# A change to a kernel

A Trainium2 kernel in raw Bass for eight cores. Each change is traced through the code before it is run; then its result is given, and at the end why.

## The inputs

From the reference program:

~~~python
kernel_name = 'mk_adaln_d1_jaxref_r4_1b4b87'
~~~

The reference program's inputs, by name, type and shape, before any split over the cores:

~~~text
L0_attn_x: float32 [8, 512, 512]
L0_attn_Wk: float32 [512, 512]
L0_attn_Wv: float32 [512, 512]
L0_attn_Wr: float32 [512, 512]
L0_attn_Wo: float32 [512, 512]
L0_attn_time_decay: float32 [16, 32]
L0_attn_time_first: float32 [16, 32]
L0_ffn_w_gate_up: float32 [4096, 512]
L0_ffn_w_proj: float32 [512, 2048]
L0_c: float32 [8, 512]
L0_wmod: float32 [512, 3072]
~~~

## The kernel

This version passes the check below. Parts that the changes do not touch are left out, as marked.

~~~python
import math
from contextlib import ExitStack
import concourse.bass as bass
from concourse import mybir
F32 = mybir.dt.float32
F32R = mybir.dt.float32r
BF16 = mybir.dt.bfloat16
ALU = mybir.AluOpType
ACT = mybir.ActivationFunctionType
CORES = 8
P = 128
T = 512
D = 512
HID = 2048
KD = D // P
TT = T // P
HALF = T // 2
GROUP = 64
NJ = HID // P
BLOCK = 1024
PIECE = 512
N_MOD = 6 * KD
RING_MOD = 4
RING_RAW = 3
RING_GU = 6
RING_Q = 5
RING_SCALE = 3
RING_HID = 3
LN_EPS = 1e-5
DEN_EPS = 1e-6
W_MIN, W_MAX = math.exp(-10.0), math.exp(10.0)
RMS_EPS = 2.0 ** -23
SCALE_MIN = 1.0011717677116394e-08
SA = tuple(2 * k for k in range(KD))
CA = tuple(2 * k + 1 for k in range(KD))
GA, SB, CB, GB = (tuple(range(2 * KD + n * KD, 3 * KD + n * KD)) for n in range(4))
SHARED_MODS = SB + CB[:2] + GB
VECTOR_CB = CB[2:]
LATE_COLUMNS = (2, 3)
BLOCKS = [("gu", 0), ("gu", 1)]
for i in range(NJ // 2 - 1):
    BLOCKS += [("gu", 2 * i + 2), ("proj", i), ("gu", 2 * i + 3)]
BLOCKS += [("proj", NJ // 2 - 1)]
POSITION = {blk: q for q, blk in enumerate(BLOCKS)}
N_BLOCKS = len(BLOCKS)
ATTN_BLOCKS = 5
PIECES = 3
LATE_BLOCKS = range(3, ATTN_BLOCKS)
POOL_SIGNS = [0, 2, 3, 4] + [q for q in range(ATTN_BLOCKS, N_BLOCKS) if BLOCKS[q][0] == "proj"]
VECTOR_SIGNS = [q for q in range(N_BLOCKS) if q not in POOL_SIGNS]
STEPS_BEFORE = 2 * (ATTN_BLOCKS + 1) + 1
GB_BESIDE = {10: GB[:2], 12: GB[2:]}
POOL_OUT = (1, 2)
VECTOR_OUT = (0, 3)
KVR_PARTS = [(c, ws) for c in (0, 1) for ws in (slice(0, 1), slice(1, 3))] + [(c, slice(0, 3)) for c in range(2, KD)]
FIRST_PRODUCTS = []
for k in range(KD):
    FIRST_PRODUCTS += [(0, 0, k, (0, 1, 2)), (0, 1, k, (0,))]
    if k > 0:
        FIRST_PRODUCTS += [(1, 0, k - 1, (0, 1, 2))]
FIRST_PRODUCTS += [(1, 0, KD - 1, (0, 1, 2))] + [(0, 1, k, (w,)) for w in (1, 2) for k in range(KD)]
T1_BANKS = (0, 1, 2, 7)
KVR_BANKS = ((3, 4, 5), (0, 1, 2))
Y_BANKS = (3, 4, 5, 6)
BCAST_BANK = 6
MEAN_BANK = 7
T2_BANKS = ((0, 1), (2, 3))
UP_BANKS = (4, 5, 6)
HOLD_BANKS = (6, 2)
WARM_UP, WARM_UP_AGAIN, HOLD_ROWS, HOLD_HALF = 90, 12, 48, 18
def attn_ffn_block(nc, x, c_row, wmod_t, w_kvr, w_o, blocks, decay_in, first_in, out):
    x_v = x.rearrange("(t p) d -> t p d", p=P)
    out_v = out.rearrange("(t p) d -> t p d", p=P)
    wmod_v = wmod_t.rearrange("(i n) p d -> i p n d", n=2)
    with ExitStack() as ctx:
        def sem(name):
            return ctx.enter_context(nc.semaphore(name))
        def keep(name, shape, dt, stack=ctx):
            return stack.enter_context(nc.sbuf_tensor(name, shape, dt))
        bank = [ctx.enter_context(nc.psum_tensor(f"bank{n}", [P, PIECE], F32)) for n in range(8)]
        with ExitStack() as early:
            kvr_hi = keep("kvr_hi", [P, KD, 3, KD, P], F32R, early)
            kvr_raw = keep("kvr_raw", [P, KD, 3, KD, P], F32, early)
        with ExitStack() as early:
            keep("kvr_hi_again", [P, KD, 3, KD, P], F32, early)
            kvr_lo = keep("kvr_lo", [P, KD, 3, KD, P], F32R, early)
        wq_proj = keep("wq_proj", [P, NJ // 2, 2, PIECE], F32R)
        h2 = keep("h2", [P, 2, KD, T], F32R)
        wo_hi = keep("wo_hi", [P, KD, D], F32R)
# ... lines 90 to 117 left out
        raw = keep("raw", [P, RING_RAW, BLOCK], F32)
        q_abs = keep("q_abs", [P, RING_Q, BLOCK], BF16)
        q_sign = keep("q_sign", [P, RING_Q, BLOCK], BF16)
        q_scale = keep("q_scale", [P, RING_SCALE, BLOCK], BF16)
        q_mask = keep("q_mask", [P, BLOCK], BF16)
# ... lines 123 to 174 left out
        h2f_ready = sem("h2f_ready")
        h2f_late_ready = sem("h2f_late_ready")
        h2_hi_ready = sem("h2_hi_ready")
        h2_lo_ready = sem("h2_lo_ready")
        kvr_hi_ready = sem("kvr_hi_ready")
        rv_hi_ready = sem("rv_hi_ready")
        kvr_lo_ready = sem("kvr_lo_ready")
        kvr_filled = sem("kvr_filled")
        exp_ready = sem("exp_ready")
        er_ready = sem("er_ready")
        clip_done = sem("clip_done")
        first_done = sem("first_done")
        den_done = sem("den_done")
        er1_ready = sem("er1_ready")
        wv_ready = sem("wv_ready")
        num_done = sem("num_done")
        prod_done = sem("prod_done")
        rec_done = sem("rec_done")
        rwf_ready = sem("rwf_ready")
        rw_hi_ready = sem("rw_hi_ready")
        rw_lo_ready = sem("rw_lo_ready")
        last_hid_lo_ready = sem("last_hid_lo_ready")
        last_ssq_ready = sem("last_ssq_ready")
        last_ready = sem("last_ready")
        last_lo_ready = sem("last_lo_ready")
        wo_scaled = sem("wo_scaled")
        wo_hi_ready = sem("wo_hi_ready")
        wo_lo_ready = sem("wo_lo_ready")
        y_filled = sem("y_filled")
        x2_ready = sem("x2_ready")
        abs_ready = sem("abs_ready")
        sign_ready = sem("sign_ready")
        mean_filled = sem("mean_filled")
        mean_read = sem("mean_read")
        scale_ready = sem("scale_ready")
        rest_ready = sem("rest_ready")
        mask_ready = sem("mask_ready")
        value_ready = sem("value_ready")
        masked = sem("masked")
        pool_wq_ready = sem("pool_wq_ready")
        vector_wq_ready = sem("vector_wq_ready")
        up_filled = sem("up_filled")
        silu_ready = sem("silu_ready")
        hid_ready = sem("hid_ready")
        hi_ready = sem("hi_ready")
        lo_ready = sem("lo_ready")
        sq_ready = sem("sq_ready")
        ssq_ready = sem("ssq_ready")
        down_done = sem("down_done")
        ssq_filled = sem("ssq_filled")
        ms_ready = sem("ms_ready")
        inv_ready = sem("inv_ready")
        out_filled = sem("out_filled")
        out_scaled = sem("out_scaled")
        out_rooted = sem("out_rooted")
        vector_out_ready = sem("vector_out_ready")
        pool_out_ready = sem("pool_out_ready")
        def gu_place(j):
            return (j + 2) % RING_GU
        def wait_wq(engine, q):
            if q in POOL_SIGNS:
                engine.wait_ge(pool_wq_ready, POOL_SIGNS.index(q) + 1)
            else:
                engine.wait_ge(vector_wq_ready, VECTOR_SIGNS.index(q) + 1)
        def wait_kvr_hi(engine, n):
            if n == 1:
                engine.wait_ge(rv_hi_ready, 1)
            else:
                engine.wait_ge(kvr_hi_ready, n + 1 if n == 0 else n)
        def quantized_place(engine, q):
            kind, n = BLOCKS[q]
            if kind == "gu":
                if n >= RING_GU:
                    engine.wait_ge(up_filled, 2 * (n - RING_GU) + 2)
                return wq_gu[:, gu_place(n)].rearrange("p k g n -> p (k g n)")
            engine.wait_ge(kvr_filled, 3 * KD)
            return wq_proj[:, n].rearrange("p a n -> p (a n)")
        def beside(j, first, count):
            return range(min(first + PIECES * max(j - 1, 0), count), min(first + PIECES * j, count))
        def pieces_beside(j):
            return beside(j, 2 * ATTN_BLOCKS, 2 * N_BLOCKS)
        def late_column(k):
            return stage[:, k - LATE_COLUMNS[0], 0:HALF]
        def columns_2_bank(n, k):
            return bank[T2_BANKS[n][k // 2]][:, (k % 2) * HALF:(k % 2 + 1) * HALF]
        def half_of(rows, k, n):
            return rows[:, k, n * HALF:(n + 1) * HALF]
        block = ctx.enter_context(nc.Block())
        @block.sync
        def _(sp):
            def load_wmod(i):
                if i >= RING_MOD:
                    last = 2 * (i - RING_MOD) + 1
                    if last in SHARED_MODS:
                        sp.wait_ge(mod_sums, SHARED_MODS.index(last) + 1)
                    else:
                        sp.wait_ge(mod_done, last + 1)
                sp.dma_start(wmod_sb[:, i % RING_MOD], wmod_v[i]).then_inc(wmod_in[i % RING_MOD], 16)
            def load_kvr(n):
                c, ws = KVR_PARTS[n]
                sp.dma_start(kvr_raw[:, c, ws], w_kvr[c][:, ws]).then_inc(kvr_in[n], 16)
            def load_raw(q):
                if q >= RING_RAW:
                    sp.wait_ge(sign_ready, q - RING_RAW + 1)
                sp.dma_start(raw[:, q % RING_RAW], blocks[q]).then_inc(raw_in[q % RING_RAW], 16)
            for t in range(TT):
# ... lines 281 to 303 left out
            load_wmod(9)
            for q in range(3, N_BLOCKS):
                load_raw(q)
                if q == ATTN_BLOCKS + 2:
                    load_wmod(10)
                    load_wmod(11)
# ... lines 310 to 316 left out
        def _(pe):
            def mean_of_groups(q, piece):
                pe.wait_ge(abs_ready, q + 1)
                if 2 * q + piece > 0:
                    pe.wait_ge(mean_read, 2 * q + piece)
                nc.tensor.matmul(bank[MEAN_BANK][:], group_mean[:], q_abs[:, q % RING_Q, piece * PIECE:(piece + 1) * PIECE],
                                 start=True, stop=True).then_inc(mean_filled, 1)
            def broadcast_gate(n, into):
                pe.wait_ge(diag_ready, (n + 1) * KD)
                for k in range(KD):
                    mm = nc.tensor.matmul(bank[into][:, k * P:(k + 1) * P], ones[:], diag[:, k, :],
                                          start=True, stop=True)
                mm.then_inc(bcast_filled, 1)
            def kvr_part(c, w):
                return [n for n, (cn, ws) in enumerate(KVR_PARTS) if cn == c and ws.start <= w < ws.stop][0]
            def first_kvr_tiles():
                for hp, wp, k, ws in FIRST_PRODUCTS:
                    for w in ws:
                        if (wp, w) == (0, 0):
                            if hp == 0:
                                pe.wait_ge(h_hi_ready, k + 1)
                            elif k < 2:
                                pe.wait_ge(h_lo_ready, k + 1)
                            else:
                                pe.wait_ge(h_lo_late_ready, k - 1)
                        if hp == 0 and k == 0 and w < 2:
                            if wp:
                                pe.wait_ge(kvr_lo_ready, kvr_part(0, w) + 1)
                            else:
                                wait_kvr_hi(pe, kvr_part(0, w))
                        last_one = (hp, wp, k) == ((1, 0, KD - 1) if w == 0 else (0, 1, KD - 1))
                        mm = nc.tensor.matmul(bank[KVR_BANKS[0][w]][:], (kvr_hi, kvr_lo)[wp][:, 0, w, k, :], h[:, hp, k, :],
                                              start=(hp, wp, k) == (0, 0, 0), stop=last_one)
                        if last_one:
                            mm.then_inc(kvr_filled, 1)
            def kvr_tile(c, w):
                into = bank[KVR_BANKS[c % 2][w]]
                products = ((0, 0), (1, 0), (0, 1)) if c == 1 else ((0, 0), (0, 1), (1, 0))
                for hp, wp in products:
                    if hp == 0 and w == KVR_PARTS[kvr_part(c, w)][1].start:
                        if wp:
                            pe.wait_ge(kvr_lo_ready, kvr_part(c, w) + 1)
                        else:
                            wait_kvr_hi(pe, kvr_part(c, w))
                    for k in range(KD):
                        if c == 1 and (hp, wp, k) == (0, 0, 0):
                            pe.wait_ge(hf_late_ready if w == 2 else hf_ready, 1 if w == 2 else w + 1)
                        first_one, last_one = (hp, wp, k) == (0, 0, 0), (hp, wp) == products[-1] and k == KD - 1
                        mm = nc.tensor.matmul(into[:], (kvr_hi, kvr_lo)[wp][:, c, w, k, :], h[:, hp, k, :],
                                              start=first_one, stop=last_one)
                mm.then_inc(kvr_filled, 1)
            def project(t, c):
                for rp, op in ((0, 0), (1, 0), (0, 1)):
                    mm = nc.tensor.matmul(bank[Y_BANKS[t]][:], rw[:, rp, c, t * P:(t + 1) * P], (wo_hi, wo_lo)[op][:, c, :],
                                          start=(c == 0 and rp == 0 and op == 0), stop=(c == KD - 1 and op == 1))
                if c == KD - 1:
                    mm.then_inc(y_filled, 1)
            def rows_2(n):
                for t in (0, 1):
                    pe.wait_ge(xn_ready, TT + 2 * n + t + 1)
                    for k in range(KD):
                        into = bank[T2_BANKS[n][k // 2]]
                        col = (k % 2) * HALF + t * P
                        mm = nc.tensor.transpose(into[:, col:col + P], xn2[:, 2 * n + t, k * P:(k + 1) * P], ident[:])
                        if t == 1:
                            mm.then_inc(t2_filled, 1)
            def up_tile(n, amid=()):
                j, g = divmod(n, 2)
                wait_wq(pe, POSITION["gu", j])
                if n >= 3:
                    pe.wait_ge(hid_ready if (n - 3) % 2 else silu_ready, (n - 3) // 2 + 1)
                for part in range(2):
                    for k in range(KD):
# ... lines 390 to 395 left out
            def first_tiles(half, part):
                tokens = slice(half * HALF, (half + 1) * HALF)
                for k in range(KD):
                    pe.wait_ge((h2_hi_ready, h2_lo_ready)[part], half * KD + k + 1)
                    if half == 0 and part == 0 and k == 0:
                        wait_wq(pe, POSITION["gu", 0])
                    for g in range(2):
                        mm = nc.tensor.matmul(bank[UP_BANKS[g]][:, tokens], wq_gu[:, gu_place(0), k, g, :],
                                              h2[:, part, k, tokens], start=(part == 0 and k == 0),
                                              stop=(part == 1 and k == KD - 1))
                        if half == 1 and part == 1 and k == KD - 1:
                            mm.then_inc(up_filled, 1)
            def down_tile(j, t):
                for part in range(2):
                    mm = nc.tensor.matmul(bank[t][:], hid_s[:, j % RING_HID, part, t * P:(t + 1) * P],
                                          wq_proj[:, j // 2, j % 2, :],
                                          start=(j == 0 and part == 0), stop=(j == NJ - 1 and part == 1))
                return mm
            def wait_down(j):
                wait_wq(pe, POSITION["proj", j // 2])
                pe.wait_ge(lo_ready, j + 1)
            def hold_clock(count, into):
                for _ in range(count):
                    nc.tensor.matmul(bank[into][:, 0:P], group_mean[:], group_mean[:], start=True, stop=True)
# ... lines 420 to 445 left out
            for c in range(KD):
# ... lines 447 to 449 left out
                if c < KD - 1:
                    pe.wait_ge(rw_lo_ready, c + 1)
                else:
                    pe.wait_ge(last_lo_ready, 1)
                for t in range(TT):
# ... lines 455 to 470 left out
            for j in range(NJ):
                pieces = [divmod(p, 2) for p in pieces_beside(j)]
                sooner = 1 if j < 2 else 0
                if j > 0:
                    up_tile(2 * j, pieces[:sooner])
# ... lines 476 to 481 left out
                if j >= 2:
# ... lines 483 to 488 left out
                    mm.then_inc(down_done, 1)
                else:
                    for q, piece in pieces[2:3]:
                        mean_of_groups(q, piece)
            pe.wait_ge(mean_read, 2 * N_BLOCKS)
            broadcast_gate(1, MEAN_BANK)
            wait_down(NJ - 2)
# ... lines 496 to 507 left out
        def _(act):
            def magnitude(q):
                act.wait_ge(raw_in[q % RING_RAW], (q // RING_RAW + 1) * 16)
                if q >= RING_Q:
                    wait_wq(act, q - RING_Q)
                nc.scalar.activation(q_abs[:, q % RING_Q, :], raw[:, q % RING_RAW], ACT.Abs).then_inc(abs_ready, 1)
            def sign_of(q):
                nc.scalar.activation(q_sign[:, q % RING_Q, :], raw[:, q % RING_RAW], ACT.Sign).then_inc(sign_ready, 1)
            def abs_and_sign(q):
                magnitude(q)
                sign_of(q)
            def take_mean(q, piece):
                act.wait_ge(mean_filled, 2 * q + piece + 1)
                if q >= RING_SCALE and piece == 0:
                    act.wait_ge(value_ready, q - RING_SCALE + 1)
                nc.scalar.activation(q_scale[:, q % RING_SCALE, piece * PIECE:(piece + 1) * PIECE], bank[MEAN_BANK][:],
                                     ACT.Copy).then_inc(mean_read, 1)
            def split_hi(n):
                c, ws = KVR_PARTS[n]
                act.wait_ge(kvr_in[n], 16)
                nc.scalar.activation(kvr_hi[:, c, ws], kvr_raw[:, c, ws], ACT.Copy).then_inc(kvr_hi_ready, 1)
            def take_gate(n, rows, into):
                act.wait_ge(bcast_filled, n + 1)
                nc.scalar.activation(rows[:], bank[into][:], ACT.Copy).then_inc(bcast_read, 1)
# ... lines 532 to 534 left out
            def columns_hi(k):
                act.wait_ge(t1_filled, k + 1)
                act.wait_ge(mod_done, 2 * k + 2)
                nc.scalar.activation(h[:, 0, k, :], bank[T1_BANKS[k]][:], ACT.Identity, scale=mod[:, CA[k]:CA[k] + 1],
                                     bias=mod[:, SA[k]:SA[k] + 1]).then_inc(h_hi_ready, 1)
            def columns(k):
                nc.scalar.activation(stage[:, k % 2, :], bank[T1_BANKS[k]][:], ACT.Identity, scale=mod[:, CA[k]:CA[k] + 1],
                                     bias=mod[:, SA[k]:SA[k] + 1]).then_inc(hf_ready, 1)
# ... lines 543 to 556 left out
            def exp_k(c):
                act.wait_ge(kvr_filled, 3 * c + 1)
                if c >= 2:
                    act.wait_ge(wv_ready, c - 1)
                nc.scalar.activation(kw[:, c % 2, :], bank[KVR_BANKS[c % 2][0]][:], ACT.Exp).then_inc(exp_ready, 1)
            def exp_r(c):
                act.wait_ge(kvr_filled, 3 * c + 2)
                if c >= 2:
                    act.wait_ge(prod_done, c - 1)
                e = er[:, c % 2, :]
                nc.scalar.activation(e, bank[KVR_BANKS[c % 2][1]][:], ACT.Exp, scale=-1.0).then_inc(er_ready, 1)
                act.wait_ge(er_ready, c + 1)
                nc.scalar.activation(e, e, ACT.Copy, bias=1.0).then_inc(er1_ready, 1)
            def split_rw_hi(c):
                if c < KD - 1:
                    act.wait_ge(rwf_ready, c + 1)
                else:
                    act.wait_ge(last_ready, 1)
                nc.scalar.activation(rw[:, 0, c, :], stage[:, c % 2, :], ACT.Copy).then_inc(rw_hi_ready, 1)
            def split_wo_hi(k):
                act.wait_ge(wo_scaled, k + 1)
                nc.scalar.activation(wo_hi[:, k, :], wo_raw[:, k, :], ACT.Copy).then_inc(wo_hi_ready, 1)
            def sum_products(n):
                act.wait_ge(mod_products, SHARED_MODS.index(n) + 1)
                w = wmod_sb[:, n // 2 % RING_MOD, n % 2, :]
                nc.scalar.activation(w, w, ACT.Copy, accum_out=mod[:, n:n + 1]).then_inc(mod_sums, 1)
            def diagonals(n, cols):
                act.wait_ge(gate_step, 4 * n + 4)
                if n > 0:
                    act.wait_ge(bcast_filled, n)
                for k in range(KD):
                    nc.scalar.activation(diag[:, k, :], ident[:], ACT.Copy,
                                         scale=mod[:, cols[k]:cols[k] + 1]).then_inc(diag_ready, 1)
# ... lines 590 to 629 left out
            sum_products(CB[1])
            act.wait_ge(mod_sums, SHARED_MODS.index(CB[1]) + 1)
            nc.scalar.activation(mod[:, CB[0]:CB[1] + 1], mod[:, CB[0]:CB[1] + 1], ACT.Copy, bias=1.0).then_inc(cb_ready, 1)
            sign_of(5)
            def columns_2(n, k, out, done):
                act.wait_ge(t2_filled, n * KD + 2 * (k // 2) + 2)
                if k < 2:
                    act.wait_ge(cb_ready, 1)
                else:
                    act.wait_ge(mod_done, GA[-1] + 1 + len(VECTOR_CB))
                nc.scalar.activation(out, columns_2_bank(n, k), ACT.Identity, scale=mod[:, CB[k]:CB[k] + 1],
                                     bias=mod[:, SB[k]:SB[k] + 1]).then_inc(done, 1)
            for n in range(2):
                for k in range(KD):
                    if n > 0 and k == LATE_COLUMNS[0]:
                        act.wait_ge(h2f_late_ready, len(LATE_COLUMNS))
                    columns_2(n, k, half_of(h2[:, 0], k, n), h2_hi_ready)
                    if n > 0 and k not in LATE_COLUMNS:
                        act.wait_ge(h2_lo_ready, k + 1)
                        columns_2(n, k, h2f[:, k, :], h2f_ready)
# ... lines 650 to 654 left out
            def split_hid(j):
                act.wait_ge(hid_ready, j + 1)
                if j >= RING_HID:
                    act.wait_ge(down_done, j - RING_HID + 1)
                nc.scalar.activation(hid_s[:, j % RING_HID, 0, :], hid[:, j % 2, :], ACT.Copy).then_inc(hi_ready, 1)
            def square(j):
                if j >= 3:
                    act.wait_ge(ssq_ready, j - 2)
                nc.scalar.activation(ssq[:] if j == 0 else hid_sq[:, j % 2, :], hid[:, j % 2, :],
                                     ACT.Square).then_inc(sq_ready, 1)
            def weight_step(u):
                (sign_of if u % 2 else magnitude)(u // 2)
            for j in range(NJ):
                pieces = [divmod(p, 2) for p in pieces_beside(j)]
                steps = list(beside(j, STEPS_BEFORE, 2 * N_BLOCKS))
                if j == 1:
                    take_mean(*pieces[0])
# ... lines 672 to 675 left out
                if j == 0:
                    take_mean(4, 1)
                    magnitude(6)
                for q, piece in pieces[0:1] if j > 1 else ():
                    take_mean(q, piece)
                for u in steps[0:1]:
# ... lines 682 to 704 left out
        def _(dve):
# ... lines 706 to 711 left out
            def row_stats(s, rows):
                nc.vector.bn_stats(ln_st[:, s, :], rows).then_inc(ln_stats, 1)
            def variance(lo, hi):
                dve.wait_ge(ln_stats, hi)
                for s in range(lo, hi):
                    nc.vector.bn_aggr(ln_mv[:, s, :], ln_st[:, s, :]).then_inc(ln_step, 1)
                dve.wait_ge(ln_step, hi)
                nc.vector.tensor_scalar(ln_ve[:, lo:hi], ln_mv[:, lo:hi, 1], LN_EPS, None, ALU.add).then_inc(ln_var, 1)
            def normalize(s, dst, rows):
                nc.vector.tensor_scalar(dst, rows, ln_mv[:, s, 0:1], rstd[:, s:s + 1],
                                        ALU.subtract, ALU.mult).then_inc(xn_ready, 1)
            def modulation(n, start=0.0):
                dve.wait_ge(wmod_in[n // 2 % RING_MOD], (n // 2 // RING_MOD + 1) * 16)
                w = wmod_sb[:, n // 2 % RING_MOD, n % 2, :]
                nc.vector.tensor_tensor_reduce(w, w, c_silu[:], 1.0, start, ALU.mult, ALU.add,
                                               mod[:, n:n + 1]).then_inc(mod_done, 1)
            def clamp(n, cols):
                gate, s = mod[:, cols[0]:cols[-1] + 1], sign[:, n, :]
                nc.vector.tensor_scalar(s, gate, 0.0, 2.0, ALU.is_ge, ALU.mult).then_inc(gate_step, 1)
                dve.wait_ge(gate_step, 4 * n + 1)
                nc.vector.tensor_scalar(s, s, -1.0, None, ALU.add).then_inc(gate_step, 1)
                dve.wait_ge(gate_step, 4 * n + 2)
                nc.vector.tensor_tensor(gate, gate, s, ALU.mult).then_inc(gate_step, 1)
                dve.wait_ge(gate_step, 4 * n + 3)
                nc.vector.scalar_tensor_tensor(out=gate, in0=gate, scalar=0.25, in1=s, op0=ALU.max,
                                               op1=ALU.mult).then_inc(gate_step, 1)
            def clamp_scale(q):
                s = q_scale[:, q % RING_SCALE, :]
                dve.wait_ge(mean_read, 2 * q + 2)
                nc.vector.tensor_scalar(s, s, SCALE_MIN, None, ALU.max).then_inc(scale_ready, 1)
            def rest(q):
                s = q_scale[:, q % RING_SCALE, :]
                dve.wait_ge(scale_ready, q + 1)
                nc.vector.tensor_tensor(s, s, q_abs[:, q % RING_Q, :], ALU.subtract).then_inc(rest_ready, 1)
            def edge(q):
                dve.wait_ge(rest_ready, q + 1)
                nc.vector.tensor_tensor(q_mask[:], q_scale[:, q % RING_SCALE, :], q_abs[:, q % RING_Q, :],
                                        ALU.is_lt).then_inc(mask_ready, 1)
            def value(q):
                a = q_abs[:, q % RING_Q, :]
                dve.wait_ge(rest_ready, q + 1)
                nc.vector.tensor_tensor(a, a, q_scale[:, q % RING_SCALE, :], ALU.add).then_inc(value_ready, 1)
            def mask(q):
                a = q_abs[:, q % RING_Q, :]
                dve.wait_ge(mask_ready, q + 1)
                dve.wait_ge(value_ready, q + 1)
                nc.vector.tensor_tensor(a, a, q_mask[:], ALU.mult).then_inc(masked, 1)
            def signed(q):
                dst = quantized_place(dve, q)
                dve.wait_ge(masked, q + 1)
                dve.wait_ge(sign_ready, q + 1)
                nc.vector.tensor_tensor(dst, q_abs[:, q % RING_Q, :], q_sign[:, q % RING_Q, :],
                                        ALU.mult).then_inc(vector_wq_ready, 1)
            def begin(q):
                clamp_scale(q)
                mask(q - 1)
            def finish(q):
                rest(q)
                if q - 1 in VECTOR_SIGNS:
                    signed(q - 1)
                edge(q)
                value(q)
            for t in range(TT):
                dve.wait_ge(x_in[t], 16)
                row_stats(t, xs[:, t])
            variance(0, TT)
            dve.wait_ge(silu_c, 1)
            modulation(SA[0])
            modulation(CA[0], 1.0)
            dve.wait_ge(ln_rstd, 1)
            for t in range(TT):
                normalize(t, xn1[:, t, :], xs[:, t, :])
            for k in range(1, KD):
                modulation(SA[k])
                modulation(CA[k], 1.0)
                if k == 1:
                    c, ws = KVR_PARTS[1]
                    dve.wait_ge(kvr_in[1], 16)
                    nc.vector.tensor_copy(kvr_hi[:, c, ws], kvr_raw[:, c, ws]).then_inc(rv_hi_ready, 1)
            k = 2
            dve.wait_ge(h_hi_ready, k + 1)
            dve.wait_ge(h_lo_ready, 1)
            nc.vector.tensor_scalar(stage[:, k % 2, :], bank[T1_BANKS[k]][:], mod[:, CA[k]:CA[k] + 1],
                                    mod[:, SA[k]:SA[k] + 1], ALU.mult, ALU.add).then_inc(hf_late_ready, 1)
            for k in (2, 3):
                if k == 2:
                    dve.wait_ge(hf_late_ready, 1)
                else:
                    dve.wait_ge(hf_ready, 3)
                nc.vector.tensor_tensor(h[:, 1, k, :], stage[:, k % 2, :], h[:, 0, k, :].bitcast(F32),
                                        ALU.subtract).then_inc(h_lo_late_ready, 1)
            for n in GA:
                modulation(n)
            dve.wait_ge(decay_ready, 2)
            def weights_and_den(c):
                k_w = kw[:, c % 2, :]
                dve.wait_ge(exp_ready, c + 1)
                nc.vector.tensor_scalar(k_w, k_w, W_MIN, W_MAX, ALU.max, ALU.min).then_inc(clip_done, 1)
                dve.wait_ge(clip_done, c + 1)
                nc.vector.tensor_tensor(k_w[:, 0:1], k_w[:, 0:1], first[:, c:c + 1], ALU.mult).then_inc(first_done, 1)
                dve.wait_ge(first_done, c + 1)
                if c >= 2:
                    dve.wait_ge(rwf_ready, c - 1)
                nc.vector.tensor_tensor_scan(den[:, c % 2, :], decay[:, c:c + 1].to_broadcast([P, T]), k_w, 0.0,
                                             ALU.mult, ALU.add).then_inc(den_done, 1)
            def denominator(c):
                d = den[:, c % 2, :]
                dve.wait_ge(er1_ready, c + 1)
                dve.wait_ge(den_done, c + 1)
                nc.vector.scalar_tensor_tensor(out=d, in0=d, scalar=DEN_EPS, in1=er[:, c % 2, :], op0=ALU.add,
                                               op1=ALU.mult).then_inc(prod_done, 1)
                dve.wait_ge(prod_done, c + 1)
                nc.vector.reciprocal(d, d).then_inc(rec_done, 1)
            def numerator(c):
                dve.wait_ge(kvr_filled, 3 * c + 3)
                nc.vector.tensor_tensor(wv[:], bank[KVR_BANKS[c % 2][2]][:], kw[:, c % 2, :], ALU.mult).then_inc(wv_ready, 1)
                dve.wait_ge(wv_ready, c + 1)
                nc.vector.tensor_tensor_scan(num[:, c % 2, :], decay[:, c:c + 1].to_broadcast([P, T]), wv[:], 0.0,
                                             ALU.mult, ALU.add).then_inc(num_done, 1)
            for c in range(KD):
                weights_and_den(c)
                denominator(c)
                numerator(c)
                if c == 0:
                    clamp(0, GA)
                if c == 1:
                    clamp_scale(0)
                    rest(0)
                    edge(0)
                    value(0)
                    mask(0)
            c = KD - 1
            dve.wait_ge(rec_done, KD)
            dve.wait_ge(num_done, KD)
            dve.wait_ge(rw_lo_ready, KD - 2)
            nc.vector.tensor_tensor(stage[:, c % 2, :], num[:, c % 2, :], den[:, c % 2, :], ALU.mult).then_inc(last_ready, 1)
            modulation(VECTOR_CB[0], 1.0)
            dve.wait_ge(rw_hi_ready, KD)
            nc.vector.tensor_tensor(rw[:, 1, c, :], stage[:, c % 2, :], rw[:, 0, c, :].bitcast(F32),
                                    ALU.subtract).then_inc(last_lo_ready, 1)
            def residual(t):
                dve.wait_ge(y_filled, t + 1)
                nc.vector.tensor_tensor(xs[:, t], bank[Y_BANKS[t]][:], xs[:, t], ALU.add).then_inc(x2_ready, 1)
            def stats_2(t):
                dve.wait_ge(x2_ready, t + 1)
                row_stats(TT + t, xs[:, t])
            def normalize_half(n):
                dve.wait_ge(ln_rstd, 2 + n)
                for t in (2 * n, 2 * n + 1):
                    normalize(TT + t, xn2[:, t, :], xs[:, t, :])
            modulation(VECTOR_CB[1], 1.0)
            clamp_scale(1)
            residual(0)
            residual(1)
            stats_2(0)
            stats_2(1)
            variance(TT, TT + 2)
            residual(2)
            rest(1)
            normalize_half(0)
            residual(3)
            stats_2(2)
            stats_2(3)
            variance(TT + 2, 2 * TT)
            edge(1)
            normalize_half(1)
            value(1)
            for k in LATE_COLUMNS:
                dve.wait_ge(t2_filled, 2 * KD)
                dve.wait_ge(mod_sums, SHARED_MODS.index(SB[k]) + 1)
                dve.wait_ge(mod_done, GA[-1] + 1 + len(VECTOR_CB))
                nc.vector.tensor_scalar(late_column(k), columns_2_bank(1, k), mod[:, CB[k]:CB[k] + 1],
                                        mod[:, SB[k]:SB[k] + 1], ALU.mult, ALU.add).then_inc(h2f_late_ready, 1)
            for q in range(2, LATE_BLOCKS[0]):
                begin(q)
                finish(q)
            for j in range(NJ):
                late = LATE_BLOCKS[j:j + 1]
                for q in late:
                    begin(q)
                if j == NJ - 2:
                    mask(N_BLOCKS - 1)
                dve.wait_ge(up_filled, 2 * j + 2)
                dve.wait_ge(silu_ready, j + 1)
                if j >= 2:
                    dve.wait_ge(lo_ready, j - 1)
                    dve.wait_ge(sq_ready, j - 1)
                nc.vector.tensor_tensor(hid[:, j % 2, :], bank[UP_BANKS[(2 * j + 1) % 3]][:], sg[:, j % 2, :],
                                        ALU.mult).then_inc(hid_ready, 1)
                for q in late:
                    finish(q)
                for p in pieces_beside(j):
                    if p % 2:
                        begin(p // 2)
                        finish(p // 2)
                if j == NJ - 2:
                    dve.wait_ge(mod_sums, len(SHARED_MODS))
                    clamp(1, GB)
            def add_last_squares(n):
                dve.wait_ge(sq_ready, NJ - 1 + n)
                nc.vector.tensor_tensor(ssq[:], ssq[:], hid_sq[:, (NJ - 2 + n) % 2, :], ALU.add).then_inc(last_ssq_ready, 1)
            dve.wait_ge(ssq_ready, NJ - 3)
            add_last_squares(0)
            j = NJ - 1
            dve.wait_ge(hi_ready, j + 1)
            nc.vector.tensor_tensor(hid_s[:, j % RING_HID, 1, :], hid[:, j % 2, :],
                                    hid_s[:, j % RING_HID, 0, :].bitcast(F32), ALU.subtract).then_inc(last_hid_lo_ready, 1)
            dve.wait_ge(last_ssq_ready, 1)
            add_last_squares(1)
            def scale_out(t):
                dve.wait_ge(out_filled, t + 1)
                nc.vector.tensor_tensor(xn2[:, t, :], bank[t][:], gb_rows[:], ALU.mult).then_inc(out_scaled, 1)
            def add_residual(t):
                dve.wait_ge(inv_ready, 1)
                dve.wait_ge(out_scaled, t + 1)
                nc.vector.scalar_tensor_tensor(out=xs[:, t], in0=xn2[:, t, :], scalar=inv[:, t:t + 1], in1=xs[:, t],
                                               op0=ALU.mult, op1=ALU.add).then_inc(vector_out_ready, 1)
            dve.wait_ge(bcast_read, 2)
            for t in range(TT):
                scale_out(t)
                if t == 0:
                    dve.wait_ge(ssq_filled, 1)
                    nc.vector.tensor_scalar(ms[:], bank[MEAN_BANK][:, 0:TT], 1.0 / HID, RMS_EPS,
                                            ALU.mult, ALU.add).then_inc(ms_ready, 1)
                if t - 1 in VECTOR_OUT:
                    add_residual(t - 1)
            add_residual(TT - 1)
        @block.gpsimd
        def _(pool):
            nc.gpsimd.memset(ident[:], 0.0).then_inc(ident_zero, 1)
            pool.wait_ge(ident_zero, 1)
            nc.gpsimd.affine_select(out=ident[:], in_=ident[:], compare_op=ALU.not_equal, fill=1.0, base=0,
                                    pattern=[[-1, P]], channel_multiplier=1).then_inc(consts, 1)
            def root(call, lo, hi):
                pool.wait_ge(ln_var, call + 1)
                nc.gpsimd.tensor_tensor(rstd[:, lo:hi], ln_ve[:, lo:hi], minus_half[:, 0:hi - lo],
                                        ALU.pow).then_inc(ln_rstd, 1)
            def split_lo(n):
                c, ws = KVR_PARTS[n]
                wait_kvr_hi(pool, n)
                nc.gpsimd.tensor_tensor(kvr_lo[:, c, ws], kvr_raw[:, c, ws], kvr_hi[:, c, ws].bitcast(F32),
                                        ALU.subtract).then_inc(kvr_lo_ready, 1)
            def quantized(q):
                dst = quantized_place(pool, q)
                pool.wait_ge(masked, q + 1)
                pool.wait_ge(sign_ready, q + 1)
                nc.gpsimd.tensor_tensor(dst, q_abs[:, q % RING_Q, :], q_sign[:, q % RING_Q, :],
                                        ALU.mult).then_inc(pool_wq_ready, 1)
            pool.wait_ge(consts, 5)
            root(0, 0, TT)
            split_lo(0)
            for k in (0, 1):
                pool.wait_ge(hf_ready, k + 1)
                nc.gpsimd.tensor_tensor(h[:, 1, k, :], stage[:, k % 2, :], h[:, 0, k, :].bitcast(F32),
                                        ALU.subtract).then_inc(h_lo_ready, 1)
            def quotient(c):
                pool.wait_ge(rec_done, c + 1)
                pool.wait_ge(num_done, c + 1)
                if c >= 2:
                    pool.wait_ge(rw_hi_ready, c - 1)
                nc.gpsimd.tensor_tensor(stage[:, c % 2, :], num[:, c % 2, :], den[:, c % 2, :],
                                        ALU.mult).then_inc(rwf_ready, 1)
            def split_rw_lo(c):
                pool.wait_ge(rw_hi_ready, c + 1)
                nc.gpsimd.tensor_tensor(rw[:, 1, c, :], stage[:, c % 2, :], rw[:, 0, c, :].bitcast(F32),
                                        ALU.subtract).then_inc(rw_lo_ready, 1)
            def mod_product(n):
                pool.wait_ge(wmod_in[n // 2 % RING_MOD], (n // 2 // RING_MOD + 1) * 16)
                w = wmod_sb[:, n // 2 % RING_MOD, n % 2, :]
                nc.gpsimd.tensor_tensor(w, w, c_silu[:], ALU.mult).then_inc(mod_products, 1)
            for n in range(1, 4):
                split_lo(n)
            mod_product(SB[0])
            mod_product(SB[1])
            split_lo(4)
            quotient(0)
            split_lo(5)
            pool.wait_ge(wo_in, 16)
            pool.wait_ge(bcast_read, 1)
            for k in range(KD):
                nc.gpsimd.tensor_tensor(wo_raw[:, k, :], wo_raw[:, k, :], ga_rows[:], ALU.mult).then_inc(wo_scaled, 1)
            split_rw_lo(0)
            quotient(1)
            def split_wo_lo(k):
                pool.wait_ge(wo_hi_ready, k + 1)
                nc.gpsimd.tensor_tensor(wo_lo[:, k, :], wo_raw[:, k, :], wo_hi[:, k, :].bitcast(F32),
                                        ALU.subtract).then_inc(wo_lo_ready, 1)
            split_wo_lo(0)
            split_rw_lo(1)
            split_wo_lo(1)
            quotient(2)
            split_wo_lo(2)
            split_rw_lo(2)
            split_wo_lo(3)
            quantized(0)
            for n in SB[2:] + CB[:2]:
                mod_product(n)
            root(1, TT, TT + 2)
            root(2, TT + 2, 2 * TT)
            for n in range(2):
                for k in range(KD):
                    if n > 0 and k in LATE_COLUMNS:
                        column = late_column(k)
                        pool.wait_ge(h2f_late_ready, k - LATE_COLUMNS[0] + 1)
                        pool.wait_ge(h2_hi_ready, n * KD + k + 1)
                    else:
                        column = h2f[:, k, :]
                        pool.wait_ge(h2f_ready, n * KD + k + 1)
                    nc.gpsimd.tensor_tensor(half_of(h2[:, 1], k, n), column, half_of(h2[:, 0], k, n).bitcast(F32),
                                            ALU.subtract).then_inc(h2_lo_ready, 1)
            def add_squares(j):
                pool.wait_ge(sq_ready, j + 1)
                if j > 1:
                    pool.wait_ge(ssq_ready, j - 1)
                nc.gpsimd.tensor_tensor(ssq[:], ssq[:], hid_sq[:, j % 2, :], ALU.add).then_inc(ssq_ready, 1)
            def split_hid_lo(j):
                pool.wait_ge(hi_ready, j + 1)
                nc.gpsimd.tensor_tensor(hid_s[:, j % RING_HID, 1, :], hid[:, j % 2, :],
                                        hid_s[:, j % RING_HID, 0, :].bitcast(F32), ALU.subtract).then_inc(lo_ready, 1)
            def masked_before(j):
                if j == 0:
                    return range(LATE_BLOCKS[0] - 1, LATE_BLOCKS[0])
                if j == 1:
                    return LATE_BLOCKS
                return [p // 2 - 1 for p in pieces_beside(j - 1) if p % 2 and p // 2 > ATTN_BLOCKS]
            for j in range(NJ):
                if j > 0:
                    split_hid_lo(j - 1)
                for q in masked_before(j):
                    if q in POOL_SIGNS:
                        quantized(q)
                if 1 < j < NJ - 1:
                    add_squares(j - 1)
                for n in GB_BESIDE.get(j, ()):
                    mod_product(n)
                if j == NJ - 2:
                    quantized(N_BLOCKS - 1)
            pool.wait_ge(ms_ready, 1)
            nc.gpsimd.tensor_tensor(inv[:], ms[:], minus_half[:], ALU.pow).then_inc(inv_ready, 1)
            for n, t in enumerate(POOL_OUT):
                pool.wait_ge(out_rooted, n + 1)
                nc.gpsimd.tensor_tensor(xs[:, t], xn2[:, t, :], xs[:, t], ALU.add).then_inc(pool_out_ready, 1)
def kernel(L0_attn_x, L0_attn_Wk, L0_attn_Wv, L0_attn_Wr, L0_attn_Wo, L0_attn_time_decay, L0_attn_time_first,
           L0_ffn_w_gate_up, L0_ffn_w_proj, L0_c, L0_wmod):
    import numpy as np
    import concourse.bacc as bacc
    from concourse.bass_utils import run_bass_kernel_spmd
    x, c = np.asarray(L0_attn_x), np.asarray(L0_c)
    kvr = np.stack([np.asarray(w).reshape(KD, P, KD, P) for w in (L0_attn_Wk, L0_attn_Wr, L0_attn_Wv)])
    gate_up = np.asarray(L0_ffn_w_gate_up).reshape(2, NJ, P, KD, P).transpose(1, 4, 3, 0, 2).reshape(NJ, P, BLOCK)
    proj = np.asarray(L0_ffn_w_proj).reshape(D, NJ // 2, 2, P).transpose(1, 3, 2, 0).reshape(NJ // 2, P, BLOCK)
    wmod = np.asarray(L0_wmod).T.reshape(6, KD, P, D)
    sa, ca, ga, sb, cb, gb = range(6)
    order = [(m, k) for k in range(KD) for m in (sa, ca)] + [(m, k) for m in (ga, sb, cb, gb) for k in range(KD)]
    shared = {
        "wmod_t": np.stack([wmod[m, k] for m, k in order]),
        "w_kvr": kvr.transpose(1, 4, 0, 3, 2),
        "w_o": np.asarray(L0_attn_Wo).T.reshape(KD, P, D).transpose(1, 0, 2),
        "blocks": np.stack([gate_up[n] if kind == "gu" else proj[n] for kind, n in BLOCKS]),
        "decay_in": np.asarray(L0_attn_time_decay).reshape(KD, P).T,
        "first_in": np.asarray(L0_attn_time_first).reshape(KD, P).T,
    }
    shared = {n: np.ascontiguousarray(a) for n, a in shared.items()}
    per_core = [{f"in_{n}": a for n, a in {"x": np.ascontiguousarray(x[b]), "c_row": np.ascontiguousarray(c[b:b + 1]),
                                           **shared}.items()} for b in range(CORES)]
    nc = bacc.Bacc("TRN2", target_bir_lowering=False, num_devices=1)
    args = [nc.dram_tensor(n, a.shape, mybir.dt.from_np(a.dtype), kind="ExternalInput").ap()
            for n, a in per_core[0].items()]
    out = nc.dram_tensor("out", (T, D), F32, kind="ExternalOutput").ap()
    attn_ffn_block(nc, *args, out)
    r = run_bass_kernel_spmd(nc, per_core, core_ids=list(range(CORES)))
    return np.stack([r.results[b]["out"] for b in range(CORES)])
~~~

## The check

Each version is built for the chip and then run in the instruction-level simulator with its race detector on. The run must end, and the outputs must be finite and agree with the reference within bounds. A version can fail by a data race, a semaphore race, a deadlock, NaN or inf, wrong values, a read of memory that it has not written, or a refusal by the build. The simulator fills memory that was never written with NaN and refuses most reads of bytes that still belong to an earlier tile.

## Change 1, to the kernel above

~~~diff
--- before.py
+++ after.py
@@ -46,8 +46,6 @@
 ATTN_BLOCKS = 5
 PIECES = 3
 LATE_BLOCKS = range(3, ATTN_BLOCKS)
-POOL_SIGNS = [0, 2, 3, 4] + [q for q in range(ATTN_BLOCKS, N_BLOCKS) if BLOCKS[q][0] == "proj"]
-VECTOR_SIGNS = [q for q in range(N_BLOCKS) if q not in POOL_SIGNS]
 STEPS_BEFORE = 2 * (ATTN_BLOCKS + 1) + 1
 GB_BESIDE = {10: GB[:2], 12: GB[2:]}
 POOL_OUT = (1, 2)
@@ -211,8 +209,8 @@
         mask_ready = sem("mask_ready")
         value_ready = sem("value_ready")
         masked = sem("masked")
-        pool_wq_ready = sem("pool_wq_ready")
-        vector_wq_ready = sem("vector_wq_ready")
+        signed_ready = sem("signed_ready")
+        wq_landed = [sem(f"wq_landed{i}") for i in range(RING_Q)]
         up_filled = sem("up_filled")
         silu_ready = sem("silu_ready")
         hid_ready = sem("hid_ready")
@@ -232,10 +230,7 @@
         def gu_place(j):
             return (j + 2) % RING_GU
         def wait_wq(engine, q):
-            if q in POOL_SIGNS:
-                engine.wait_ge(pool_wq_ready, POOL_SIGNS.index(q) + 1)
-            else:
-                engine.wait_ge(vector_wq_ready, VECTOR_SIGNS.index(q) + 1)
+            engine.wait_ge(wq_landed[q % RING_Q], (q // RING_Q + 1) * 16)
         def wait_kvr_hi(engine, n):
             if n == 1:
                 engine.wait_ge(rv_hi_ready, 1)
@@ -757,17 +752,16 @@
                 dve.wait_ge(value_ready, q + 1)
                 nc.vector.tensor_tensor(a, a, q_mask[:], ALU.mult).then_inc(masked, 1)
             def signed(q):
-                dst = quantized_place(dve, q)
+                a = q_abs[:, q % RING_Q, :]
                 dve.wait_ge(masked, q + 1)
                 dve.wait_ge(sign_ready, q + 1)
-                nc.vector.tensor_tensor(dst, q_abs[:, q % RING_Q, :], q_sign[:, q % RING_Q, :],
-                                        ALU.mult).then_inc(vector_wq_ready, 1)
+                nc.vector.tensor_tensor(a, a, q_sign[:, q % RING_Q, :], ALU.mult).then_inc(signed_ready, 1)
             def begin(q):
                 clamp_scale(q)
                 mask(q - 1)
             def finish(q):
                 rest(q)
-                if q - 1 in VECTOR_SIGNS:
+                if q > 0:
                     signed(q - 1)
                 edge(q)
                 value(q)
@@ -891,6 +885,7 @@
                     begin(q)
                 if j == NJ - 2:
                     mask(N_BLOCKS - 1)
+                    signed(N_BLOCKS - 1)
                 dve.wait_ge(up_filled, 2 * j + 2)
                 dve.wait_ge(silu_ready, j + 1)
                 if j >= 2:
@@ -953,10 +948,8 @@
                                         ALU.subtract).then_inc(kvr_lo_ready, 1)
             def quantized(q):
                 dst = quantized_place(pool, q)
-                pool.wait_ge(masked, q + 1)
-                pool.wait_ge(sign_ready, q + 1)
-                nc.gpsimd.tensor_tensor(dst, q_abs[:, q % RING_Q, :], q_sign[:, q % RING_Q, :],
-                                        ALU.mult).then_inc(pool_wq_ready, 1)
+                pool.wait_ge(signed_ready, q + 1)
+                nc.gpsimd.dma_start(dst, q_abs[:, q % RING_Q, :]).then_inc(wq_landed[q % RING_Q], 16)
             pool.wait_ge(consts, 5)
             root(0, 0, TT)
             split_lo(0)
@@ -1038,8 +1031,7 @@
                 if j > 0:
                     split_hid_lo(j - 1)
                 for q in masked_before(j):
-                    if q in POOL_SIGNS:
-                        quantized(q)
+                    quantized(q)
                 if 1 < j < NJ - 1:
                     add_squares(j - 1)
                 for n in GB_BESIDE.get(j, ()):
~~~

### Trace

1. The diff, hunk by hunk.
- Constants: `POOL_SIGNS` and `VECTOR_SIGNS` are removed.
- Semaphores: `pool_wq_ready` and `vector_wq_ready` go; `signed_ready` and five `wq_landed{i}` come.
- `wait_wq`: waits on `wq_landed[q % RING_Q]` for `(q // RING_Q + 1) * 16`.
- `signed(q)`: multiplies in place in `q_abs` slot q % 5 and increments `signed_ready`; it no longer calls `quantized_place`.
- `finish(q)`: the condition on the sign becomes `if q > 0`.
- Vector's FFN loop: `signed(N_BLOCKS - 1)` after `mask(N_BLOCKS - 1)` at j = NJ - 2.
- `quantized(q)`: waits `signed_ready >= q + 1`, then a gpsimd DMA from `q_abs` to the `wq_gu` or `wq_proj` place, +16 on `wq_landed`.
- Pool's FFN loop: `quantized(q)` for every q in `masked_before(j)`.

2. Constants. NJ = 2048 / 128 = 16. `BLOCKS` has 2 + 7 * 3 + 1 = 24 entries, so N_BLOCKS = 24. The first ones are q0 = gu 0, q1 = gu 1, q2 = gu 2, q3 = proj 0, q4 = gu 3, q5 = gu 4. Old `POOL_SIGNS` began 0, 2, 3, 4; q = 1 belonged to Vector. The printed uses of the two removed lists are all edited. Whether omitted lines use them cannot be seen; nothing rests on that.

3. Semaphores: two removed and six added, a net growth of four. The printed list is well short of the 256 that the Trainium skill's overview gives per core, though part of it is left out. No sign of exhaustion.

4. Is the new DMA legal? `nc.gpsimd.dma_start(dst, q_abs[...])` has a BF16 source and an F32R destination, so it casts. The Trainium skill's DMA page ties a cast during DMA to SWDGE, that is to GpSimd, and this is issued there. Both sides are SBUF, [128, 1024], partitions in dim 0. No refusal follows from these operands.

5. Which blocks does Vector sign? `signed` is called from `finish(q)`, as `signed(q - 1)`, and once for q = 23. The calls of `finish` need listing.
- Block 0 is done in the c == 1 trip: `clamp_scale(0)`, `rest(0)`, `edge(0)`, `value(0)`, `mask(0)`. No `finish`.
- Block 1 is written out by hand: `clamp_scale(1)`, then `rest(1)`, `edge(1)`, `value(1)` among the residual steps. No `finish(1)` either.
- `for q in range(2, LATE_BLOCKS[0])` is range(2, 3): `begin(2)`, `finish(2)`. That runs `mask(1)` and `signed(1)`.
- Later, `finish(3)` and `finish(4)` run beside j = 0 and 1, then the odd pieces from 11 up run `finish(5)` to `finish(23)`.

So the signs made are for q = 1 to 23. Is there a `signed(0)` anywhere? The only caller that could pass 0 is `finish(1)`, which the printed Vector code never calls. The omitted lines at the start of Vector's block (706 to 711) precede the definition of `signed` and cannot usefully call it. Block 0's sign is never applied.

6. What does `quantized(0)` then wait for? `pool.wait_ge(signed_ready, q + 1)` with q = 0 asks for 1. The first increment of `signed_ready` comes from `signed(1)`, inside `finish(2)`. By value, the wait could be met by the wrong block's increment, which would send unsigned magnitudes into `wq_gu`. Whether that increment can ever arrive depends on what precedes `finish(2)`.

7. Vector's order before `finish(2)`: `residual(0)`, `residual(1)`, `stats_2`, `variance(TT, TT + 2)`, `residual(2)`, `rest(1)`, `normalize_half(0)`, and on to the `LATE_COLUMNS` loop. `normalize_half(0)` begins with `dve.wait_ge(ln_rstd, 2 + n)`, with n = 0, so 2.

8. Who increments `ln_rstd`? Only `root` on Pool, +1 each: `root(0, 0, TT)` early, then `root(1, TT, TT + 2)` and `root(2, ...)`. Pool's order after the wo splits is
`split_wo_lo(3)`, `quantized(0)`, `for n in SB[2:] + CB[:2]: mod_product(n)`, `root(1, TT, TT + 2)`.
Thus `ln_rstd` is 1 until Pool gets beyond `quantized(0)`. The wait in `quantized` stands in Pool's in-order stream; nothing after it is issued first.

9. The cycle in numbers: Pool at `quantized(0)` needs `signed_ready` 1, holding 0. Vector at `normalize_half(0)` needs `ln_rstd` 2, holding 1. Vector's only route to `signed_ready` 1 is beyond that wait, and Pool's only route to `ln_rstd` 2 is beyond its own. In the version before, Pool waited there for `masked >= 1`, given by `mask(0)` in the c == 1 trip, ahead of the normalization. That early producer is what the new wait lost.

There is a second arc too: the `LATE_COLUMNS` loop needs `mod_sums` for SB[2], which needs the `mod_product` that also stands behind `quantized(0)`.

10. Which blocks does Pool move? `quantized(0)` is explicit; `masked_before(0)` = range(2, 3) gives 2; `masked_before(1)` gives 3 and 4; from j = 2 the filter `p // 2 > ATTN_BLOCKS` gives q = 5 upwards; the last is 23. Block 1 has no call. `magnitude(6)` then does `wait_wq(act, 1)`, asking `wq_landed[1] >= 16`, and the next DMA on that semaphore is block 6's own, which needs `magnitude(6)`. A second deadlock, independent of the first.

11. The end count: signs for 1 to 23 total 23 increments, while `quantized(23)` waits for 24. A third stall, reached only if the others were absent.

12. Do races come earlier? The in-place `signed` follows `masked >= q + 1` on Vector itself, and reuse of a `q_abs` slot waits on `wq_landed`, whose DMA reads the slot. A `q_sign` slot is likewise rewritten only by a later `sign_of`, behind `magnitude`. The new accesses all lie behind the stalled point: no new instruction executes before `quantized(0)` stops Pool, so nothing new can race before then. Buffers touched ahead of it keep their old waits.

13. Weighing. The Pool–Vector cycle at `quantized(0)` and `normalize_half(0)` holds on every schedule and is the first changed point that executes. The missing DMA for block 1 and the short final count come later. The mismatched wait of step 6 and the wrong values it would bring are never reached. The forecast is that the run stops with Pool and Vector waiting for each other.

Verdict before the run: it deadlocks (chance of passing: 2 in 100).

### Result

The version deadlocked.

~~~text
DeadlockException: Deadlock detected!
simulate(): machine quiescent with 38 timeline(s) still parked — deadlock:
  core 0 I-1383: parked on SemWait { wait: SyncWait { sync_type: semaphore, id: 187, ant_name: Some("wq_landed0"), wait_mode: sem_ge_imm, wait_value: Some(16), wait_reg: None }, receive_overhead_ns: 8 }
  core 0 I-1931: parked on SemWait { wait: SyncWait { sync_type: semaphore, id: 138, ant_name: Some("ln_rstd"), wait_mode: sem_ge_imm, wait_value: Some(2), wait_reg: None }, receive_overhead_ns: 7 }
[cut]
~~~

## Trying a fix

Steps 9 to 11 found it: `ln_rstd` 2 is Vector's wait; `wq_landed0` 16 is likely `magnitude(5)`; the message is cut. A repair must supply `signed(0)` before `normalize_half(0)`, `quantized(1)`, and a Pool order in which copies do not stand behind `split_hid_lo`.

~~~diff
--- before.py
+++ after.py
@@ -863,4 +863,5 @@
             residual(2)
             rest(1)
+            signed(0)
             normalize_half(0)
             residual(3)
@@ -1024,13 +1025,13 @@
             def masked_before(j):
                 if j == 0:
-                    return range(LATE_BLOCKS[0] - 1, LATE_BLOCKS[0])
+                    return range(1, LATE_BLOCKS[0])
                 if j == 1:
                     return LATE_BLOCKS
                 return [p // 2 - 1 for p in pieces_beside(j - 1) if p % 2 and p // 2 > ATTN_BLOCKS]
             for j in range(NJ):
+                for q in masked_before(j):
+                    quantized(q)
                 if j > 0:
                     split_hid_lo(j - 1)
-                for q in masked_before(j):
-                    quantized(q)
                 if 1 < j < NJ - 1:
                     add_squares(j - 1)
~~~

`signed_ready` now counts blocks 0 to 23 in order and every block is copied. `magnitude(10)` at j = 3 waits for block 5, which Pool copies at its own j = 3; copying before `split_hid_lo(2)` would remove a cycle if the left-out lines put `split_hid(2)` behind `magnitude(10)`. Those copies need only Vector's j = 2 work. Left-out Scalar lines and the casting DMA are the remaining risks; a pass is likelier than not. Chance of passing: 77 in 100.

The patched version passed the check.

The run confirms the three edits together (`signed(0)`, `range(1, LATE_BLOCKS[0])` and the copies ahead of `split_hid_lo`); the patched version was not run on a chip. The patch cures the fault. The third edit is not proven to be needed: "must supply" overstates the new Pool order, which guesses where the left-out lines put `split_hid`. It gives up issuing `split_hid_lo(j - 1)` before the copies' waits.

## Why change 1 failed

The deciding rule is the code's in-order streams: a wait can be met only by an increment that does not itself stand behind that wait. The Trainium skill's PSUM page calls the Vector and GpSimd queues strict FIFO. Before the change these lines were protected by `mask(0)`, which came ahead of the normalization. A chip would be harmed as well (not run): the same waits cannot be met there.

The trace in hindsight. Steps 5 to 9 decided it. Step 10 is right about the set of blocks but loose about the trip in "from j = 2 the filter `p // 2 > ATTN_BLOCKS` gives q = 5 upwards". At j = 2 the list comes from `pieces_beside(1)`, pieces 10 to 12, whose only odd piece is 11, and 11 // 2 = 5 is not above 5: nothing is moved. Blocks 5 and 6 come at j = 3, from pieces 13 and 15. Steps 10 and 11 name the further stalls (block 1 never moved; 23 signs against 24); neither was reached, and the patched version has neither. Step 12's slot reuse leans partly on left-out lines, such as where `magnitude(5)` stands. Step 13 is wrong that the mismatched wait of step 6 is never reached: it is the very wait in `quantized(0)` at which Pool parks, and only its being met by `signed(1)`, with the wrong values after it, is never reached.

To carry over. When a split job moves from two engines to one that now signals the other, list every block index that the new producer handles, hand-unrolled first blocks included, and check that each producing call precedes any wait that depends on its consumer's later work.
